# A change to a kernel

A Trainium2 kernel in raw Bass. Each change is traced through the code before it is run; then its result is given, and at the end why.

## The inputs

From the reference program:

~~~python
kernel_name = 'mk_adaln_ffn_d1_seqx_r8_489a11'
~~~

The reference program's inputs, by name, type and shape:

~~~text
x: float32 [8, 128, 256]
cond_2048: float32 [8, 256]
L0_cond_ada_w: float32 [256, 1536]
L0_cond_ada_b: float32 [1536]
L0_cond_qkv_w: float32 [256, 6144]
L0_cond_qkv_b: float32 [6144]
L0_cond_out_w: float32 [2048, 256]
L0_cond_out_b: float32 [256]
L0_cond_ffn_w1: float32 [256, 1024]
L0_cond_ffn_b1: float32 [1024]
L0_cond_ffn_w2: float32 [1024, 256]
L0_cond_ffn_b2: float32 [256]
L0_ffn_W_fc: float32 [1024, 256]
L0_ffn_W_proj: float32 [256, 1024]
~~~

## The kernel

This version passes the check below. Parts that the changes do not touch are left out, as marked.

~~~python
from contextlib import ExitStack
import concourse.bass as bass
from concourse import mybir
F32 = mybir.dt.float32
F32R = mybir.dt.float32r
BF16 = mybir.dt.bfloat16
ALU = mybir.AluOpType
ACT = mybir.ActivationFunctionType
AX = mybir.AxisListType
P = 128
B = 8
D = 256
KD = D // P
H = 16
HG = 4
NG = H // HG
SQ = 4
NQ = B // SQ
TQ = SQ * P
HID = 1024
NC = HID // P
UG = NQ * HG
NU = NG * UG
GROUP = 64
SCALE = float(P) ** -0.5
LN_EPS = 1e-6
RMS_EPS = 2.0 ** -23
CLIP = 172 * 2.0 ** -34
HALF_UP = 257.0 / 512.0
SHIFT1, SCALE1, GATE1, SHIFT2, SCALE2, GATE2 = (KD * n for n in range(6))
# ... lines 31 to 36 left out
BQ, BK, BV, BS, BO, BY = 0, 1, 2, 3, 4, 6
def adaln_block(nc, x, cond, ada_w, ada_b, qkv_w, qkv_b, out_w, out_b, ffn_w1, ffn_b1, ffn_w2, ffn_b2,
                w_fc, w_proj, out):
    ctx = ExitStack()
    with ctx:
        def sb(name, shape, dt=F32):
            return ctx.enter_context(nc.sbuf_tensor(name, shape, dt))
        def sem(name):
            return ctx.enter_context(nc.semaphore(name))
        xt = sb("xt", [P, B, D])
        xr = sb("xr", [P, B, D])
        yT = sb("yT", [P, KD, B * P])
        xfull = sb("xfull", [P, KD, TQ])
        x_hi = sb("x_hi", [P, KD, B * P], F32R)
        x_lo = sb("x_lo", [P, KD, B * P], F32R)
        raw_qk = sb("raw_qk", [P, 2 * KD, HG * P])
        raw_v = sb("raw_v", [P, KD, HG * P])
        raw_o = sb("raw_o", [P, HG, D])
        raw_w2 = sb("raw_w2", [P, NC * D // 2])
        wqk_hi = sb("wqk_hi", [P, 2 * KD, HG * P], F32R)
        wqk_lo = sb("wqk_lo", [P, 2 * KD, HG * P], F32R)
        wv_hi = sb("wv_hi", [P, KD, HG * P], F32R)
        wv_lo = sb("wv_lo", [P, KD, HG * P], F32R)
        wo_hi = sb("wo_hi", [P, HG, D], F32R)
        wo_lo = sb("wo_lo", [P, HG, D], F32R)
        w1_hi = sb("w1_hi", [P, KD * HID], F32R)
        w1_lo = sb("w1_lo", [P, KD * HID], F32R)
        w2_hi = sb("w2_hi", [P, NC * D], F32R)
        w2_lo = sb("w2_lo", [P, NC * D], F32R)
        v_hi = sb("v_hi", [P, B, HG * P], F32R)
        v_lo = sb("v_lo", [P, B, HG * P], F32R)
        q_hi = sb("q_hi", [P, TQ], F32R)
        q_lo = sb("q_lo", [P, TQ], F32R)
        k_hi = sb("k_hi", [P, TQ], F32R)
        k_lo = sb("k_lo", [P, TQ], F32R)
        prob = sb("prob", [P, 2, SQ, P])
        p_split = sb("p_split", [P, SQ, 2, P], F32R)
        o_hi = sb("o_hi", [P, TQ], F32R)
        o_lo = sb("o_lo", [P, TQ], F32R)
# ... lines 76 to 79 left out
        hbuf = sb("hbuf", [P, 2, TQ])
# ... lines 81 to 93 left out
        ident = sb("ident", [P, P])
        ident_bf = sb("ident_bf", [P, P], BF16)
        neg_half = sb("neg_half", [P, SQ])
        stats = sb("stats", [P, 2 * B, 6])
# ... lines 98 to 104 stand in the diff
        rows = t_up[:, :].bitcast(F32)
        crow, arow, brow = rows[0:B, 0:D], rows[0:NA, D:D + P], rows[0:NBIAS - NA, D + P:D + 2 * P]
# ... lines 107 to 116 stand in the diff
        bank += [pv_pair[:, 0:TQ], pv_pair[:, TQ:2 * TQ]]
        bank += [ctx.enter_context(nc.psum_tensor(f"bank{n}", [P, TQ], F32)) for n in range(BY, 8)]
        pv_main, pv_rest = (pv_pair[:, :].rearrange("p (s x t) -> p s x t", s=SQ, x=2)[:, :, n, :] for n in range(2))
        cond_in, arow_in, bias_in, ada1_in, ada2_in = (
            sem(n) for n in ("cond_in", "arow_in", "bias_in", "ada1_in", "ada2_in"))
        x_in = [sem(f"x{n}_in") for n in range(NQ)]
        wqk_in, wv_in, wo_in, tern_in = sem("wqk_in"), sem("wv_in"), sem("wo_in"), sem("tern_in")
        w1_in, w2_in, out_done_dma = sem("w1_in"), sem("w2_in"), sem("out_stored")
        zeroed, ident_set, half_set = sem("zeroed"), sem("ident_set"), sem("half_set")
# ... lines 126 to 129 left out
        mod_a, mod_d, xs_hi, xs_lo = sem("mod_a"), sem("mod_d"), sem("xs_hi"), sem("xs_lo")
        wqk_h, wqk_l, wv_h, wv_l, wo_h, wo_l = (
            sem(n) for n in ("wqk_h", "wqk_l", "wv_h", "wv_l", "wo_h", "wo_l"))
        w1_h, w1_l, w2_h, w2_l = (sem(n) for n in ("w1_h", "w1_l", "w2_h", "w2_l"))
        q_mm, k_mm, s_mm, t_mm, v_mm, pv_mm, out_mm = (
            sem(n) for n in ("q_mm", "k_mm", "s_mm", "t_mm", "v_mm", "pv_mm", "out_mm"))
        q_h, k_h, exp_done, p_h, o_h, v_h = (sem(n) for n in ("q_h", "k_h", "exp_done", "p_h", "o_h", "v_h"))
        o_main = sem("o_main")
        max_done, nb_done, rinv_done, q_l, k_l, p_l, o_l, v_l, y_acc = (
            sem(n) for n in ("max_done", "nb_done", "rinv_done", "q_l", "k_l", "p_l", "o_l", "v_l", "y_acc"))
        norm_done = sem("norm_done")
        t_cast, t_summed, t_scaled, t_thrd, t_cmp, t_q, t_done = (
            sem(n) for n in ("t_cast", "t_summed", "t_scaled", "t_thrd", "t_cmp", "t_q", "t_done"))
        gated, gt_mm, xr_done, xrt_mm, xrT_done = (
            sem(n) for n in ("gated", "gt_mm", "xr_done", "xrt_mm", "xrT_done"))
# ... lines 145 to 153 stand in the diff
        w2_v = ffn_w2.rearrange("(n c p) d -> n p c d", n=2, p=P)
        fc_v = w_fc.rearrange("(g n p) d -> g p n d", g=NG, p=P)
        proj_v = w_proj.rearrange("(m p) (g c) -> g p m c", p=P, g=NG)
        V_AT = {1: (4, 5), 2: (6, 7), 5: (0, 1), 6: (2, 3)}
        W1_AT = {4: (0, 1), 5: (2,), 6: (3,)}
        W2_AT = {2: 0, 3: 1, 6: 2, 7: 3}
# ... lines 160 to 162 left out
        def group_units(G, js, last=False):
            for j in js:
                g, jj = (G, j) if j < UG else (G + 1, j - UG)
                vs = V_AT.get(jj, ())
                if last and jj in (5, 6):
                    vs = ()
# ... lines 169 to 174 stand in the diff
            sp.dma_start(crow, cond).then_inc(cond_in, 16)
            sp.dma_start(arow, ada_b.rearrange("(n p) -> n p", p=P)).then_inc(arow_in, 16)
            sp.dma_start(ada_w1, ada_w[:, 0:2 * D].rearrange("(k p) n -> p k n", p=P)).then_inc(ada1_in, 16)
            sp.dma_start(xt[:, SQ:B, :], x[SQ:B].rearrange("b t d -> t b d")).then_inc(x_in[1], 16)
            for s in range(2):
                sp.dma_start(raw_qk[:, s * KD:(s + 1) * KD, :], qkv_v[0, s]).then_inc(wqk_in, 16)
# ... lines 181 to 215 left out
        def _(pool):
# ... lines 217 to 235 left out
            def w2_lo_part(n):
                s, r = slice(n * TQ, (n + 1) * TQ), slice(n % 2 * TQ, (n % 2 + 1) * TQ)
                lo_part(w2_lo[:, s], raw_w2[:, r], w2_hi[:, s], w2_h, n + 1, w2_l)
            def rstd_of(e):
                s = slice(e * SQ, (e + 1) * SQ)
                pool.wait_ge(mv_done, e + 1)
                nc.gpsimd.tensor_scalar(var_eps[:, s], mv[:, s, 1], LN_EPS, 1.0, ALU.add, ALU.mult).then_inc(ve_done, 1)
                if e == 0:
                    pool.wait_ge(half_set, 1)
                pool.wait_ge(ve_done, e + 1)
                nc.gpsimd.tensor_tensor(rstd[:, s], var_eps[:, s], neg_half[:, :], ALU.pow).then_inc(rstd_done, 1)
            def normalise(i, j):
                pool.wait_ge(rinv_done, i + 1)
                e = prob[:, j % 2, :, :]
                nc.gpsimd.tensor_tensor(e, e, rinv[:, j % 2, :].unsqueeze(2).broadcast_to([P, SQ, P]),
                                        ALU.mult).then_inc(norm_done, 1)
# ... lines 252 to 254 left out
            def ternary_values(G):
                pool.wait_ge(t_q, G + 1)
                dst = t_w[:, G, :] if isinstance(G, int) else t_w[:, bass.ds(G, 1), :].rearrange("p g n -> p (g n)")
                nc.gpsimd.tensor_tensor(dst.rearrange("p (s c) -> p s c", c=GROUP),
                                        t_up[:, :].rearrange("p (s c) -> p s c", c=GROUP),
                                        t_scale[:, :].unsqueeze(2).broadcast_to([P, NS, GROUP]), ALU.mult).then_inc(t_done, 1)
            def unit(G, j, last=False):
                normalise(UG * G + j, j)
                if j == 0:
                    wqk_lo_part(3, HG * G + 4)
                if j == 1:
                    wo_lo_part(0, 2 * G + 1)
# ... lines 267 to 277 stand in the diff
                if j == 5:
                    wqk_lo_part(0, HG * G + HG + 1)
                    wqk_lo_part(1, HG * G + HG + 2)
                if j == 6:
                    wqk_lo_part(2, HG * G + HG + 3)
# ... lines 283 to 291 left out
            with pool.Fori(0, NG - 1) as G:
                for g, j, _, _ in group_units(G, range(2, UG + 2)):
                    unit(g, j)
                    if j == 0:
                        ternary_signs(G)
                    if j == 1:
# ... lines 298 to 318 stand in the diff
                nc.scalar.activation(hi, raw, ACT.Copy).then_inc(hi_sem, 1)
            def wv_hi_part(k, loaded):
# ... lines 321 to 328 left out
            def modulate(e, shift, scale, src):
                quad = e % NQ
                act.wait_ge(xt_done, e + 1)
                act.wait_ge(ada_ready, 1 if e < NQ else 2)
                if e >= 1:
                    act.wait_ge(xs_lo, KD * e)
                for s in range(SQ):
                    b = quad * SQ + s
                    m = nc.scalar.activation(xfull[:, 0, s * P:(s + 1) * P], src[0][:, s * P:(s + 1) * P], ACT.Identity,
                                             bias=ada[:, shift, b:b + 1], scale=ada[:, scale, b:b + 1])
                m.then_inc(mod_a, 1)
                act.wait_ge(mod_a, e + 1)
                hi_part(x_hi[:, 0, cols(quad)], xfull[:, 0, :], xs_hi)
                act.wait_ge(mod_d, e + 1)
                hi_part(x_hi[:, 1, cols(quad)], xfull[:, 1, :], xs_hi)
# ... lines 344 to 357 left out
            def unit(G, j, vs, more, last=False):
# ... lines 359 to 362 left out
                for s in range(SQ):
                    e = nc.scalar.activation(prob[:, j % 2, s, :], bank[BS][:, s * P:(s + 1) * P], ACT.Exp,
                                             bias=nbias[:, j % 2, s:s + 1], scale=SCALE,
                                             accum_out=rowsum[:, j % 2, s:s + 1])
# ... lines 367 to 426 left out
            p_hi_part(NU - 1)
            def copy_xrT(quad):
                act.wait_ge(xrt_mm, quad + 1)
# ... lines 430 to 436 stand in the diff
                n = NC * quad + c
# ... lines 438 to 444 stand in the diff
            def x3_hi(quad):
                for k in range(KD):
                    act.wait_ge(x3_done, KD * quad + k + 1)
# ... lines 448 to 455 stand in the diff
                    x3_hi(0)
# ... lines 457 to 487 stand in the diff
            dve.wait_ge(ident_set, 1)
            nc.vector.tensor_copy(ident_bf[:, :], ident[:, :]).then_inc(ident_set, 1)
            def stats_of(e, src):
                quad = e % NQ
                for s in range(SQ):
                    m = nc.vector.bn_stats(stats[:, e * SQ + s, :], src[:, quad * SQ + s, :])
                m.then_inc(st_done, 1)
                dve.wait_ge(st_done, e + 1)
                for s in range(SQ):
                    m = nc.vector.bn_aggr(mv[:, e * SQ + s, :], stats[:, e * SQ + s, :])
                m.then_inc(mv_done, 1)
            def normalise(e, src):
                quad = e % NQ
                dve.wait_ge(mv_done, e + 1)
                dve.wait_ge(rstd_done, e + 1)
# ... lines 503 to 512 stand in the diff
                quad = e % NQ
                dve.wait_ge(xt_done, e + 1)
                dve.wait_ge(ada_ready, 1 if e < NQ else 2)
                if e:
                    dve.wait_ge(xs_lo, KD * e)
                for s in range(SQ):
                    b = quad * SQ + s
                    m = nc.vector.tensor_scalar(xfull[:, 1, s * P:(s + 1) * P], src[1][:, s * P:(s + 1) * P],
                                                ada[:, scale + 1, b:b + 1], ada[:, shift + 1, b:b + 1], ALU.mult, ALU.add)
                m.then_inc(mod_d, 1)
                dve.wait_ge(mod_d, e + 1)
                split_lo(quad, KD * e)
# ... lines 525 to 529 left out
            def biased_lo(lo, psum, at, hi, ready, count, lo_sem):
                dve.wait_ge(ready, count)
                nc.vector.scalar_tensor_tensor(out=lo[:, :], in0=psum[:, :], scalar=bias[:, bass.ds(at, 1)],
                                               in1=hi[:, :].bitcast(F32), op0=ALU.add, op1=ALU.subtract).then_inc(lo_sem, 1)
            def plain_lo(lo, psum, hi, ready, count, lo_sem):
                dve.wait_ge(ready, count)
                nc.vector.tensor_tensor(lo, psum, hi.bitcast(F32), ALU.subtract).then_inc(lo_sem, 1)
            def v_lo_part(b, count, src=BV):
# ... lines 538 to 549 stand in the diff
                nc.vector.tensor_tensor(lo, pv_rest, left, ALU.add).then_inc(o_l, 1)
            def before(G, j, n):
                return (G, j - n) if j >= n else (G - 1, UG + j - n)
            def accumulate(i, G, quad, last=False):
                dve.wait_ge(out_mm, i + 1)
                dve.wait_ge(y_acc, NQ * G + quad + 1)
# ... lines 556 to 571 left out
            def ternary_scale(G):
# ... lines 573 to 578 left out
                nc.vector.tensor_scalar(t_thr[:, :], t_scale[:, :], HALF_UP, None, ALU.mult).then_inc(t_thrd, 1)
            def ternary_compare(G, sign):
                dve.wait_ge(t_thrd, G + 1)
                w = t_bf[:, :].rearrange("p (s c) -> p s c", c=GROUP)
                dst = (t_up if sign > 0 else t_dn)[:, :].rearrange("p (s c) -> p s c", c=GROUP)
                nc.vector.scalar_tensor_tensor(out=dst, in0=w, scalar=float(sign), in1=t_thr[:, :].unsqueeze(2).broadcast_to([P, NS, GROUP]),
                                               op0=ALU.mult, op1=ALU.is_gt).then_inc(t_cmp, 1)
            def add_residual(quad):
# ... lines 587 to 596 stand in the diff
                dve.wait_ge(s_mm, i + 1)
                nc.vector.tensor_reduce(negmax[:, j % 2, :], bank[BS][:, :].rearrange("p (s t) -> p s t", s=SQ),
                                        axis=AX.X, op=ALU.max, negate=True).then_inc(max_done, 1)
                dve.wait_ge(max_done, i + 1)
                nc.vector.tensor_scalar(nbias[:, j % 2, :], negmax[:, j % 2, :], SCALE, None, ALU.mult).then_inc(nb_done, 1)
                if not isinstance(i, int) or i >= 2:
# ... lines 603 to 615 stand in the diff
                if j == 5:
# ... lines 617 to 624 stand in the diff
                    ternary_compare(G, 1 if j == 4 else -1)
                if vs:
                    v_lo_part(vs[1], v_count(G, j, 1), BQ)
# ... lines 628 to 630 left out
            nc.vector.tensor_copy(condT[:, :, :], bank[7][:, 0:KD * B].rearrange("p (k b) -> p k b", k=KD)).then_inc(small_cp, 1)
# ... lines 632 to 658 left out
            with dve.Fori(0, NG - 1) as G:
                for g, j, vs, more in group_units(G, range(2, UG + 2)):
                    unit(g, j, vs, more)
            for g, j, vs, more in group_units(NG - 1, range(2, UG), last=True):
# ... lines 663 to 671 stand in the diff
                plain_lo(v_lo[:, c, :], hbuf[:, n % 2, :], v_hi[:, c, :], h_h, n + 1, h_l)
            def x3_steps(quad):
                def gate(c):
                    def step():
                        if c == 0:
                            dve.wait_ge(f2_mm, quad + 1)
                            dve.wait_ge(xs_lo, KD * (4 + quad))
# ... lines 679 to 683 left out
                def residual(c):
                    def step():
                        dve.wait_ge(f2_gated, KD * quad + c + 1)
                        dve.wait_ge(xrT_done, quad + 1)
                        nc.vector.tensor_tensor(xfull[:, c, :], xfull[:, c, :], yT[:, c, cols(quad)], ALU.add).then_inc(x3_done, 1)
                    return step
# ... lines 690 to 702 stand in the diff
                if c == 0:
# ... lines 704 to 706 left out
                if c == 2:
                    residual0()
# ... lines 709 to 729 stand in the diff
                for n, (ah, al, bh, bl) in enumerate(terms):
                    nc.tensor.matmul(dst, ah, bh, start=start and n == 0, stop=False)
                    nc.tensor.matmul(dst, ah, bl, start=False, stop=False)
                    m = nc.tensor.matmul(dst, al, bh, start=False, stop=stop and n == len(terms) - 1)
                return m
# ... lines 735 to 772 left out
            def out_product(G, j):
                a, quad = j % HG, j // HG
                pe.wait_ge(o_l, UG * G + j + 1)
                pe.wait_ge(wo_l, 2 * G + 1 + a // 2)
                if a == 0:
                    pe.wait_ge(y_acc, NQ * G + quad + 1)
                for c in range(KD):
                    m = split_mm(bank[BY + c][:, :], [(wo_hi[:, a, c * P:(c + 1) * P], wo_lo[:, a, c * P:(c + 1) * P],
                                                       o_hi[:, :], o_lo[:, :])], start=a == 0, stop=a == HG - 1)
# ... lines 782 to 788 stand in the diff
                scores(i, known and i == 0)
                if not known or i >= 1:
                    transpose_p(i - 1, (j - 1) % 2, None if blocks is None else blocks - 1)
                if more:
                    if blocks is not None:
                        pe.wait_ge(v_l, blocks)
                    qk_products(*((G, j + 1) if j < UG - 1 else (G + 1, 0)))
                if extra:
                    extra()
                VG = G + 1 if j in (5, 6) else G
                if vs:
                    pe.wait_ge(p_l, i)
# ... lines 801 to 808 stand in the diff
            pe.wait_ge(ident_set, 1)
# ... lines 810 to 814 left out
            nc.tensor.transpose(bank[6][:, 0:NA], arow, ident[0:NA, 0:NA]).then_inc(small_t, 1)
            def ada_product(c0, c1, w):
                for c in range(c0, c1):
                    for k in range(KD):
                        m = nc.tensor.matmul(bank[5][:, c * B:(c + 1) * B], w[:, k, (c - c0) * P:(c - c0 + 1) * P],
                                             condT[:, k, :], start=k == 0, stop=k == KD - 1)
# ... lines 821 to 829 stand in the diff
            ada_product(0, GATE1, ada_w1)
# ... lines 831 to 834 left out
            nc.tensor.transpose(bank[4][:, 0:NBIAS - NA], brow, ident[0:NBIAS - NA, 0:NBIAS - NA]).then_inc(small_t, 1)
            pe.wait_ge(xs_lo, KD)
# ... lines 837 to 851 left out
            with pe.Fori(0, NG - 1) as G:
                for g, j, vs, more in group_units(G, range(2, UG + 2)):
                    unit(g, j, vs, more)
            def transpose_y(quad):
# ... lines 856 to 862 stand in the diff
                pe.wait_ge(xr_done, quad + 1)
                for c in range(KD):
# ... lines 865 to 973 stand in the diff
_OUTS = [((8, 128, 256), 'float32')]
# ... lines 975 to 991 left out
~~~

## The check

Each version is built for the chip and then run in the instruction-level simulator with its race detector on. The run must end, and the outputs must be finite and agree with the reference within bounds. A version can fail by a data race, a semaphore race, a deadlock, NaN or inf, wrong values, a read of memory that it has not written, or a refusal by the build. The simulator fills memory that was never written with NaN and refuses most reads of bytes that still belong to an earlier tile.

## Change 1, to the kernel above

~~~diff
--- before.py
+++ after.py
@@ -98,7 +98,7 @@
         mv = sb("mv", [P, 2 * B, 2])
         var_eps = sb("var_eps", [P, 2 * B])
         rstd = sb("rstd", [P, 2 * B])
-        ssq = sb("ssq", [P, B, 2])
+        ones = sb("ones", [P, 2], F32R)
         ms = sb("ms", [P, B])
         rms = sb("rms", [P, B])
         xn = prob[:, :, :, :].rearrange("p a s t -> p (a s t)").rearrange("p (s d) -> p s d", s=SQ)
@@ -107,10 +107,18 @@
         ada_w1 = hbuf[:, :, :]
         ada_w2 = xr[:, :, :].rearrange("p (k a) d -> p k (a d)", k=KD)
         raw_w1 = raw_qk[:, :, :].rearrange("p a b -> p (a b)")
-        relu = raw_qk[:, :, :]
+        xn2 = raw_qk[:, 2:4, :].rearrange("p a b -> p (a b)").rearrange("p (s d) -> p s d", s=SQ)
+        relu = raw_w2[:, :].rearrange("p (n t) -> p n t", n=2)
+        h2 = raw_qk[:, 0:2, :]
+        h2_sum = raw_qk[:, 2:4, :]
+        h2_hi, h2_lo = (q_hi, k_hi), (q_lo, k_lo)
+        w1_chunks, wv_chunks, wo_chunks = (
+            tuple(t.rearrange("p (c t) -> p c t", t=TQ) for t in (hi, lo)) for hi, lo in (
+                (w1_hi[:, :], w1_lo[:, :]),
+                (wv_hi[:, :, :].rearrange("p a b -> p (a b)"), wv_lo[:, :, :].rearrange("p a b -> p (a b)")),
+                (wo_hi[:, :, :].rearrange("p a b -> p (a b)"), wo_lo[:, :, :].rearrange("p a b -> p (a b)"))))
         w1T = wqk_hi[:, :, :].rearrange("p a b -> p (a b)")
         w2T = wqk_lo[:, :, :].rearrange("p a b -> p (a b)")
-        junk = hbuf
         pv_left = hbuf[:, 0, :]
         bank = [ctx.enter_context(nc.psum_tensor(f"bank{n}", [P, TQ], F32)) for n in range(BO)]
         pv_pair = ctx.enter_context(nc.psum_tensor("pv_pair", [P, 2 * TQ], F32))
@@ -145,9 +153,10 @@
         f1_mm, gelu_done, h_h, h_l, f2_mm, f2_gated, x3_done = (
             sem(n) for n in ("f1_mm", "gelu_done", "h_h", "h_l", "f2_mm", "f2_gated", "x3_done"))
         wt_mm, wt_cp = sem("wt_mm"), sem("wt_cp")
-        z_mm, relu_done, sq_done, ssq_done, ht_mm, ht_h, ht_l, y3_mm, fin = (
-            sem(n) for n in ("z_mm", "relu_done", "sq_done", "ssq_done", "ht_mm", "ht_h", "ht_l", "y3_mm", "fin"))
-        ms_done, me_done, rms_done = sem("ms_done"), sem("me_done"), sem("rms_done")
+        relu_done = sem("relu_done")
+        z_mm, r_done, r_h, r_l, sq_done, sq_sum, sum_h, sum_l, sum_mm, y3_mm, fin = (
+            sem(n) for n in ("z_mm", "r_done", "r_h", "r_l", "sq_done", "sq_sum", "sum_h", "sum_l", "sum_mm", "y3_mm", "fin"))
+        ones_set, ms_done, rms_done = sem("ones_set"), sem("ms_done"), sem("rms_done")
         block = ctx.enter_context(nc.Block())
         qkv_v = qkv_w.rearrange("(k p) (s g n) -> g s p k n", p=P, s=3, g=NG)
         out_v = out_w.rearrange("(g a p) d -> g p a d", g=NG, a=HG)
@@ -169,6 +178,12 @@
                 yield g, jj, vs, not (last and jj == UG - 1)
         def cols(quad, s=None):
             return slice(quad * TQ, (quad + 1) * TQ) if s is None else slice((quad * SQ + s) * P, (quad * SQ + s + 1) * P)
+        def hidden(quad, c):
+            if quad == 1:
+                return v_hi[:, c, :], v_lo[:, c, :]
+            if c < 4:
+                return tuple(t[:, c, :] for t in w1_chunks)
+            return tuple(t[:, c % 2, :] for t in (wv_chunks if c < 6 else wo_chunks))
         @block.sync
         def _(sp):
             sp.dma_start(xt[:, 0:SQ, :], x[0:SQ].rearrange("b t d -> t b d")).then_inc(x_in[0], 16)
@@ -267,11 +282,13 @@
                 if j == 2:
                     wo_lo_part(1, 2 * G + 2)
                 if last:
-                    if j in W2_AT:
-                        w2_lo_part(W2_AT[j])
                     if j in (4, 5, 6):
                         for n in W1_AT[j]:
                             w1_lo_part(n)
+                    if j == UG - 2:
+                        rstd_of(2)
+                    if j in W2_AT:
+                        w2_lo_part(W2_AT[j])
                     return
                 if j in (3, 4):
                     wv_lo_part(j - 3, KD * G + KD + j - 2)
@@ -298,21 +315,18 @@
                         ternary_values(G)
             for j in range(2, UG):
                 unit(NG - 1, j, last=True)
-            rstd_of(2)
             ternary_signs(NG - 1)
+            rstd_of(3)
             ternary_values(NG - 1)
-            rstd_of(3)
-            for b in range(B):
-                for n in range(2):
-                    pool.wait_ge(relu_done, 2 * b + n + 1)
-                    r = relu[:, 2 * (b % 2) + n, :]
-                    nc.gpsimd.tensor_tensor(r, r, r, ALU.mult).then_inc(sq_done, 1)
-                pool.wait_ge(ssq_done, 2 * b + 2)
-                nc.gpsimd.tensor_tensor(ms[:, b:b + 1], ssq[:, b, 0:1], ssq[:, b, 1:2], ALU.add).then_inc(ms_done, 1)
-                pool.wait_ge(ms_done, b + 1)
-                nc.gpsimd.tensor_scalar(ms[:, b:b + 1], ms[:, b:b + 1], 1.0 / HID, RMS_EPS, ALU.mult, ALU.add).then_inc(me_done, 1)
-                pool.wait_ge(me_done, b + 1)
-                nc.gpsimd.tensor_tensor(rms[:, b:b + 1], ms[:, b:b + 1], neg_half[:, 0:1], ALU.pow).then_inc(rms_done, 1)
+            for quad in range(NQ):
+                for c in range(1, NC):
+                    pool.wait_ge(sq_done, NC * quad + c + 1)
+                    if c > 1:
+                        pool.wait_ge(sq_sum, (NC - 1) * quad + c - 1)
+                    nc.gpsimd.tensor_tensor(h2_sum[:, quad, :], h2_sum[:, quad, :], h2[:, c % 2, :], ALU.add).then_inc(sq_sum, 1)
+                pool.wait_ge(ms_done, quad + 1)
+                nc.gpsimd.tensor_tensor(rms[:, quad * SQ:(quad + 1) * SQ], ms[:, quad * SQ:(quad + 1) * SQ], neg_half[:, :],
+                                        ALU.pow).then_inc(rms_done, 1)
         @block.scalar
         def _(act):
             def hi_part(hi, raw, hi_sem):
@@ -430,7 +444,6 @@
                 for c in range(KD):
                     m = nc.scalar.activation(yT[:, c, cols(quad)], bank[2 + c][:, :], ACT.Copy)
                 m.then_inc(xrT_done, 1)
-            copy_xrT(0)
             modulate(2, SHIFT2, SCALE2, bank[0:2])
             o_hi_part(NG - 1, UG - 1)
             def ffn1_gelu(quad, c):
@@ -438,7 +451,7 @@
                 act.wait_ge(f1_mm, n + 1)
                 if n >= 2:
                     act.wait_ge(h_l, n - 1)
-                nc.scalar.activation(hbuf[:, n % 2, :], bank[BO + n % 2][:, :], ACT.Gelu,
+                nc.scalar.activation(hbuf[:, n % 2, :], bank[n % 2][:, :], ACT.Gelu,
                                      bias=bias[:, F1B + c:F1B + c + 1]).then_inc(gelu_done, 1)
                 act.wait_ge(gelu_done, n + 1)
                 hi_part(v_hi[:, c, :], hbuf[:, n % 2, :], h_h)
@@ -448,8 +461,12 @@
                     hi_part(x_hi[:, k, cols(quad)], xfull[:, k, :], xs_hi)
             for c in range(NC):
                 ffn1_gelu(0, c)
-            modulate(3, SHIFT2, SCALE2, bank[0:2])
+                if c == 6:
+                    copy_xrT(0)
+            modulate(3, SHIFT2, SCALE2, bank[BO:BO + 2])
             copy_xrT(1)
+            act.wait_ge(half_set, 1)
+            nc.scalar.activation(ones[:, :], neg_half[:, 0:2], ACT.Copy, scale=-2.0).then_inc(ones_set, 1)
             for c in range(NC):
                 ffn1_gelu(1, c)
                 if c == 4:
@@ -457,31 +474,42 @@
             for n in range(4):
                 act.wait_ge(wt_mm, n + 1)
                 dst = (w1T, w2T)[n // 2]
-                hi_part(dst[:, (n % 2) * HID:(n % 2 + 1) * HID], bank[n][:, :].bitcast(BF16), wt_cp)
-            def relu_of(b):
-                for n in range(2):
-                    act.wait_ge(z_mm, 2 * b + n + 1)
-                    if b >= 2:
-                        act.wait_ge(ht_mm, b - 1)
-                        act.wait_ge(ssq_done, 2 * b - 2)
-                    nc.scalar.activation(relu[:, 2 * (b % 2) + n, :], bank[2 * (b % 2) + n][:, :],
-                                         ACT.Relu).then_inc(relu_done, 1)
-            def sum_squares(b):
-                for n in range(2):
-                    act.wait_ge(sq_done, 2 * b + n + 1)
-                    if 2 * b + n >= 1:
-                        act.wait_ge(ssq_done, 2 * b + n)
-                    nc.scalar.activation(junk[:, n, :], relu[:, 2 * (b % 2) + n, :], ACT.Square,
-                                         accum_out=ssq[:, b, n:n + 1]).then_inc(ssq_done, 1)
-            relu_of(0)
+                hi_part(dst[:, (n % 2) * HID:(n % 2 + 1) * HID], bank[2 + n][:, :].bitcast(BF16), wt_cp)
+            def relu_of(quad, c):
+                n = NC * quad + c
+                act.wait_ge(z_mm, n + 1)
+                if n >= 2:
+                    act.wait_ge(r_done, n - 1)
+                nc.scalar.activation(relu[:, n % 2, :], bank[n % 2][:, :], ACT.Relu).then_inc(relu_done, 1)
+            def ternary_hidden(quad, c):
+                n = NC * quad + c
+                act.wait_ge(r_done, n + 1)
+                hi_part(hidden(quad, c)[0], hbuf[:, n % 2, :], r_h)
+                if c:
+                    if c > 2:
+                        act.wait_ge(sq_sum, (NC - 1) * quad + c - 2)
+                    elif quad:
+                        act.wait_ge(sq_sum, (NC - 1) * quad)
+                    dst = h2[:, c % 2, :]
+                else:
+                    dst = h2_sum[:, quad, :]
+                nc.scalar.activation(dst, hbuf[:, n % 2, :], ACT.Square).then_inc(sq_done, 1)
+            def sum_hi(quad):
+                act.wait_ge(sq_sum, (NC - 1) * (quad + 1))
+                hi_part(h2_hi[quad][:, :], h2_sum[:, quad, :], sum_h)
+            relu_of(0, 0)
+            for c in range(NC):
+                if c + 1 < NC:
+                    relu_of(0, c + 1)
+                ternary_hidden(0, c)
             x3_hi(1)
-            for b in range(B):
-                if b + 1 < B:
-                    relu_of(b + 1)
-                sum_squares(b)
-                act.wait_ge(ht_mm, b + 1)
-                for n in range(2):
-                    hi_part(v_hi[:, 2 * (b % 2) + n, :], bank[BO + n][:, :], ht_h)
+            sum_hi(0)
+            relu_of(1, 0)
+            for c in range(NC):
+                if c + 1 < NC:
+                    relu_of(1, c + 1)
+                ternary_hidden(1, c)
+            sum_hi(1)
         @block.vector
         def _(dve):
             nc.vector.memset(yT[:, :, :], 0.0).then_inc(y_acc, 1)
@@ -503,10 +531,11 @@
                 if e:
                     dve.wait_ge(xt_done, e)
                 if e == NQ:
-                    dve.wait_ge(t_mm, NU)
+                    dve.wait_ge(w1_l, 4)
+                xn_e = xn if e < NQ else xn2
                 for s in range(SQ):
                     n = e * SQ + s
-                    m = nc.vector.tensor_scalar(xn[:, s, :], src[:, quad * SQ + s, :], mv[:, n, 0:1], rstd[:, n:n + 1],
+                    m = nc.vector.tensor_scalar(xn_e[:, s, :], src[:, quad * SQ + s, :], mv[:, n, 0:1], rstd[:, n:n + 1],
                                                 ALU.subtract, ALU.mult)
                 m.then_inc(xn_done, 1)
             def modulate(e, shift, scale, src):
@@ -538,12 +567,12 @@
                 plain_lo(v_lo[:, b, :], bank[src][:, :], v_hi[:, b, :], v_h, count, v_l)
             def p_lo_part(i):
                 plain_lo(p_split[:, :, 1, :], bank[BV][:, :].rearrange("p (s t) -> p s t", s=SQ), p_split[:, :, 0, :], p_h, i + 1, p_l)
-            def o_lo_part(G, j):
+            def o_lo_part(G, j, left=pv_left):
                 i = UG * G + j
                 dve.wait_ge(o_h, i + 1)
                 if not isinstance(i, int) or i:
                     dve.wait_ge(o_l, i)
-                left, hi, lo = (t.rearrange("p (s t) -> p s t", s=SQ) for t in (pv_left, o_hi[:, :], o_lo[:, :]))
+                left, hi, lo = (t.rearrange("p (s t) -> p s t", s=SQ) for t in (left, o_hi[:, :], o_lo[:, :]))
                 nc.vector.scalar_tensor_tensor(out=left, in0=pv_main, scalar=bias[:, bass.ds(HG * G + VB + j % HG, 1)],
                                                in1=hi.bitcast(F32), op0=ALU.add, op1=ALU.subtract).then_inc(o_main, 1)
                 dve.wait_ge(o_main, i + 1)
@@ -587,10 +616,9 @@
                 dve.wait_ge(gt_mm, quad + 1)
                 for n in range(2):
                     s = slice(quad * SQ + 2 * n, quad * SQ + 2 * n + 2)
-                    m = nc.vector.tensor_tensor(xr[:, s, :].rearrange("p s d -> p (s d)"), bank[n][:, :],
+                    m = nc.vector.tensor_tensor(xr[:, s, :].rearrange("p s d -> p (s d)"), bank[BO + n][:, :],
                                                 xt[:, s, :].rearrange("p s d -> p (s d)"), ALU.add)
                 m.then_inc(xr_done, 1)
-                dve.wait_ge(xr_done, quad + 1)
             def unit(G, j, vs, more, last=False):
                 i = UG * G + j
                 first = isinstance(i, int) and i == 0
@@ -603,13 +631,13 @@
                     o_lo_part(*before(G, j, 2))
                 if not first:
                     p_lo_part(i - 1)
-                if last and j == UG - 1:
-                    add_residual(0)
                 dve.wait_ge(exp_done, i + 1)
                 nc.vector.reciprocal(rinv[:, j % 2, :], rowsum[:, j % 2, :]).then_inc(rinv_done, 1)
                 if more:
                     G1, j1 = (G, j + 1) if j < UG - 1 else (G + 1, 0)
                     biased_lo(q_lo, bank[BQ], HG * G1 + QB + j1 % HG, q_hi, q_h, i + 2, q_l)
+                    if last and j == UG - 2:
+                        add_residual(0)
                     biased_lo(k_lo, bank[BK], HG * G1 + KB + j1 % HG, k_hi, k_h, i + 2, k_l)
                 if vs:
                     v_lo_part(vs[0], v_count(G, j, 0))
@@ -617,8 +645,11 @@
                     accumulate(i - 2, G, 0, last)
                 if j == 1 and not (isinstance(G, int) and G == 0):
                     accumulate(i - 2, G - 1, 1)
+                if last and j == UG - 2:
+                    dve.wait_ge(xr_done, 1)
+                    stats_of(2, xr)
                 if last and j == UG - 1:
-                    stats_of(2, xr)
+                    normalise(2, xr)
                 if j == 3:
                     ternary_scale(G)
                 if j in (4, 7):
@@ -663,9 +694,8 @@
                 unit(g, j, vs, more, last=True)
             p_lo_part(NU - 1)
             o_lo_part(NG - 1, UG - 2)
-            normalise(2, xr)
             modulate(2, SHIFT2, SCALE2, bank[0:2])
-            o_lo_part(NG - 1, UG - 1)
+            o_lo_part(NG - 1, UG - 1, h2[:, 0, :])
             accumulate(NU - 1, NG - 1, 1, last=True)
             def h_lo_part(quad, c):
                 n = NC * quad + c
@@ -690,13 +720,13 @@
                 return gate(0), gate(1), residual(0), residual(1)
             for c in range(NC):
                 h_lo_part(0, c)
-                if c == 0:
+                if c == 2:
                     add_residual(1)
-                if c == 2:
+                    dve.wait_ge(xr_done, 2)
                     stats_of(3, xr)
                 if c == 5:
                     normalise(3, xr)
-            modulate(3, SHIFT2, SCALE2, bank[0:2])
+            modulate(3, SHIFT2, SCALE2, bank[BO:BO + 2])
             gate0, gate1, residual0, residual1 = x3_steps(0)
             for c in range(NC):
                 h_lo_part(1, c)
@@ -709,21 +739,58 @@
                     residual1()
                 if c == 5:
                     split_lo(0, KD * 4)
+            def ternary_r(quad, c):
+                n = NC * quad + c
+                r = relu[:, n % 2, :]
+                dve.wait_ge(relu_done, n + 1)
+                if n >= 2:
+                    dve.wait_ge(sq_done, n - 1)
+                    dve.wait_ge(r_l, n - 1)
+                else:
+                    dve.wait_ge(h_l, 2 * NC - 1 + n)
+                nc.vector.tensor_tensor(hbuf[:, n % 2, :], r, r, ALU.mult).then_inc(r_done, 1)
+            def ternary_r_lo(quad, c):
+                n = NC * quad + c
+                hi, lo = hidden(quad, c)
+                plain_lo(lo, hbuf[:, n % 2, :], hi, r_h, n + 1, r_l)
+            def sum_lo(quad):
+                plain_lo(h2_lo[quad][:, :], h2_sum[:, quad, :], h2_hi[quad][:, :], sum_h, quad + 1, sum_l)
+            def mean_squares(quad):
+                dve.wait_ge(sum_mm, quad + 1)
+                nc.vector.tensor_scalar(ms[:, quad * SQ:(quad + 1) * SQ],
+                                        bank[BY + quad][:, 0:2 * SQ].rearrange("p (s x) -> p s x", x=2)[:, :, 0],
+                                        1.0 / HID, RMS_EPS, ALU.mult, ALU.add).then_inc(ms_done, 1)
+            def finish(b):
+                dve.wait_ge(y3_mm, b + 1)
+                dve.wait_ge(rms_done, b // SQ + 1)
+                nc.vector.scalar_tensor_tensor(out=xr[:, b, :], in0=bank[2 + b % SQ][:, 0:D], scalar=rms[:, b:b + 1],
+                                               in1=xt[:, b, :], op0=ALU.mult, op1=ALU.add).then_inc(fin, 1)
+            for c in range(NC):
+                ternary_r(0, c)
+                if c:
+                    ternary_r_lo(0, c - 1)
+            ternary_r_lo(0, NC - 1)
             for step in x3_steps(1):
                 step()
             split_lo(1, KD * 5)
-            def finish(b):
-                dve.wait_ge(y3_mm, b + 1)
-                dve.wait_ge(rms_done, b + 1)
-                nc.vector.scalar_tensor_tensor(out=xr[:, b, :], in0=bank[BY + b % 2][:, 0:D], scalar=rms[:, b:b + 1],
-                                               in1=xt[:, b, :], op0=ALU.mult, op1=ALU.add).then_inc(fin, 1)
-            for b in range(B):
-                for n in range(2):
-                    p = 2 * (b % 2) + n
-                    plain_lo(v_lo[:, p, :], bank[BO + n][:, :], v_hi[:, p, :], ht_h, 2 * b + n + 1, ht_l)
-                if b:
-                    finish(b - 1)
-            finish(B - 1)
+            for c in range(NC):
+                ternary_r(1, c)
+                if c:
+                    ternary_r_lo(1, c - 1)
+                if c == 1:
+                    sum_lo(0)
+                if c == 3:
+                    mean_squares(0)
+                if c == 5:
+                    finish(0)
+                    finish(1)
+            ternary_r_lo(1, NC - 1)
+            finish(2)
+            finish(3)
+            sum_lo(1)
+            mean_squares(1)
+            for b in range(SQ, B):
+                finish(b)
         @block.tensor
         def _(pe):
             def split_mm(dst, terms, start=True, stop=True):
@@ -782,7 +849,7 @@
                 m.then_inc(out_mm, 1)
             def before(G, j, n):
                 return (G, j - n) if j >= n else (G - 1, UG + j - n)
-            def unit(G, j, vs, more, extra=None):
+            def unit(G, j, vs, more, extra=None, after_pv=None):
                 i = UG * G + j
                 known = isinstance(i, int)
                 blocks = UG * G + SQ + {2: 2, 3: 4, 6: 6, 7: 8}[j] if j in ((2, 3) if known and G == NG - 1 else (2, 3, 6, 7)) else None
@@ -801,8 +868,12 @@
                     v_block(VG, vs[0])
                 if not known or i >= 2:
                     out_product(*before(G, j, 2))
+                if extra:
+                    pe.wait_ge(xr_done, 1)
                 if not known or i >= 1:
                     pv(*before(G, j, 1))
+                if after_pv:
+                    after_pv()
                 if vs:
                     pe.wait_ge(q_l, i + 2)
                     v_block(VG, vs[1], BQ)
@@ -821,9 +892,10 @@
                 m.then_inc(ada_mm, 1)
             def transpose_x(e, dst):
                 pe.wait_ge(xn_done, e + 1)
+                src = xn if e < NQ else xn2
                 for k in range(KD):
                     for s in range(SQ):
-                        m = nc.tensor.transpose(dst[k][:, s * P:(s + 1) * P], xn[:, s, k * P:(k + 1) * P], ident[:, :])
+                        m = nc.tensor.transpose(dst[k][:, s * P:(s + 1) * P], src[:, s, k * P:(k + 1) * P], ident[:, :])
                 m.then_inc(xt_done, 1)
             pe.wait_ge(small_cp, 1)
             pe.wait_ge(ada1_in, 16)
@@ -856,7 +928,7 @@
                 pe.wait_ge(gated, quad + 1)
                 for s in range(SQ):
                     for c in range(KD):
-                        m = nc.tensor.transpose(bank[s // 2][:, (s % 2) * D + c * P:(s % 2) * D + (c + 1) * P],
+                        m = nc.tensor.transpose(bank[BO + s // 2][:, (s % 2) * D + c * P:(s % 2) * D + (c + 1) * P],
                                                 yT[:, c, cols(quad, s)], ident[:, :])
                 m.then_inc(gt_mm, 1)
             def transpose_xr(quad):
@@ -865,109 +937,125 @@
                     for s in range(SQ):
                         m = nc.tensor.transpose(bank[2 + c][:, s * P:(s + 1) * P], xr[:, quad * SQ + s, c * P:(c + 1) * P], ident[:, :])
                 m.then_inc(xrt_mm, 1)
+            def transpose_y0():
+                pe.wait_ge(o_l, NU - 3)
+                transpose_y(0)
             for g, j, vs, more in group_units(NG - 1, range(2, UG), last=True):
-                unit(g, j, vs, more, extra=(lambda: transpose_y(0)) if j == UG - 1 else None)
+                unit(g, j, vs, more, extra=transpose_y0 if j == UG - 2 else None,
+                     after_pv=(lambda: transpose_x(2, bank[0:2])) if j == UG - 1 else None)
             transpose_p(NU - 1, 1)
             out_product(NG - 1, UG - 2)
             pv(NG - 1, UG - 1)
-            transpose_xr(0)
-            transpose_x(2, bank[0:2])
-            out_product(NG - 1, UG - 1)
             def ffn1(quad, c):
                 n = NC * quad + c
                 if n >= 2:
                     pe.wait_ge(gelu_done, n - 1)
-                split_mm(bank[BO + n % 2][:, :],
+                split_mm(bank[n % 2][:, :],
                          [(w1_hi[:, k * HID + c * P:k * HID + (c + 1) * P], w1_lo[:, k * HID + c * P:k * HID + (c + 1) * P],
                            x_hi[:, k, cols(quad)], x_lo[:, k, cols(quad)]) for k in range(KD)]).then_inc(f1_mm, 1)
+            def ffn2_chunk(quad, n, c):
+                if c == 0:
+                    pe.wait_ge(h_l, NC * quad + n + 1)
+                w = slice(n * D + c * P, n * D + (c + 1) * P)
+                m = split_mm(bank[BY + c][:, :], [(w2_hi[:, w], w2_lo[:, w], v_hi[:, n, :], v_lo[:, n, :])],
+                             start=n == 0, stop=n == NC - 1)
+                if n == NC - 1 and c == KD - 1:
+                    m.then_inc(f2_mm, 1)
             def ffn2(quad, c):
                 for n in range(NC):
-                    if c == 0:
-                        pe.wait_ge(h_l, NC * quad + n + 1)
-                    w = slice(n * D + c * P, n * D + (c + 1) * P)
-                    m = split_mm(bank[BY + c][:, :], [(w2_hi[:, w], w2_lo[:, w], v_hi[:, n, :], v_lo[:, n, :])],
-                                 start=n == 0, stop=n == NC - 1)
-                if c == KD - 1:
-                    m.then_inc(f2_mm, 1)
+                    ffn2_chunk(quad, n, c)
             pe.wait_ge(xs_lo, 3 * KD)
             pe.wait_ge(w1_l, 4)
-            pe.wait_ge(o_l, NU)
             for c in range(NC):
                 ffn1(0, c)
-                if c == 2:
+                if c == 0:
+                    out_product(NG - 1, UG - 1)
+                if c == 5:
+                    transpose_xr(0)
+                if c == 3:
                     transpose_y(1)
             pe.wait_ge(w2_l, 4)
             pe.wait_ge(y_acc, NQ * NG + 1)
-            transpose_x(3, bank[0:2])
+            ffn2(0, 0)
+            pe.wait_ge(xr_done, 2)
+            transpose_x(3, bank[BO:BO + 2])
             pe.wait_ge(xrT_done, 1)
             transpose_xr(1)
-            for c in range(KD):
-                ffn2(0, c)
+            ffn2(0, 1)
             pe.wait_ge(xs_lo, 4 * KD)
-            for c in range(NC):
-                ffn1(1, c)
-            pe.wait_ge(t_done, NG)
-            pe.wait_ge(ident_set, 2)
-            pe.wait_ge(xrT_done, 2)
             fc = t_w[:, :, 0:PIECE].rearrange("p g (n d) -> p g n d", n=2)
             proj = t_w[:, :, PIECE:2 * PIECE].rearrange("p g (m c) -> p g m c", m=2)
-            for k in range(KD):
-                dst = bank[k][:, :].bitcast(BF16)
+            def transpose_fc(k):
+                dst = bank[2 + k][:, :].bitcast(BF16)
                 for c in range(NC):
                     m = nc.tensor.transpose(dst[:, c * P:(c + 1) * P], fc[:, c // 2, c % 2, k * P:(k + 1) * P], ident_bf[:, :])
                 m.then_inc(wt_mm, 1)
-            for half in range(2):
-                dst = bank[2 + half][:, :].bitcast(BF16)
+            def transpose_proj(half):
+                dst = bank[4 + half][:, :].bitcast(BF16)
                 for c in range(NC // 2):
                     n = half * (NC // 2) + c
                     for mm in range(KD):
                         m = nc.tensor.transpose(dst[:, c * D + mm * P:c * D + (mm + 1) * P],
                                                 proj[:, n // 2, mm, (n % 2) * P:(n % 2 + 1) * P], ident_bf[:, :])
                 m.then_inc(wt_mm, 1)
+            for c in range(NC):
+                ffn1(1, c)
+                if c == 3:
+                    pe.wait_ge(t_done, NG)
+                    pe.wait_ge(ident_set, 2)
+                    pe.wait_ge(xrT_done, 2)
+                if c in (3, 4):
+                    transpose_fc(c - 3)
+                if c in (5, 6):
+                    transpose_proj(c - 5)
+            def ternary1(quad, c):
+                n = NC * quad + c
+                if n >= 2:
+                    pe.wait_ge(relu_done, n - 1)
+                for k in range(KD):
+                    w = w1T[:, k * HID + c * P:k * HID + (c + 1) * P]
+                    for part in (x_hi, x_lo):
+                        m = nc.tensor.matmul(bank[n % 2][:, :], w, part[:, k, cols(quad)],
+                                             start=k == 0 and part is x_hi, stop=k == KD - 1 and part is x_lo)
+                m.then_inc(z_mm, 1)
+            def ternary2(quad, c, seqs):
+                pe.wait_ge(r_l, NC * quad + c + 1)
+                for s in seqs:
+                    if quad and c == 0:
+                        pe.wait_ge(fin, s + 1)
+                    for n, part in enumerate(hidden(quad, c)):
+                        m = nc.tensor.matmul(bank[2 + s][:, 0:D], part[:, s * P:(s + 1) * P], w2T[:, c * D:(c + 1) * D],
+                                             start=c == 0 and n == 0, stop=c == NC - 1 and n == 1)
+                    if c == NC - 1:
+                        m.then_inc(y3_mm, 1)
+            def sum_squares(quad):
+                pe.wait_ge(sum_l, quad + 1)
+                for s in range(SQ):
+                    for n, part in enumerate((h2_hi[quad], h2_lo[quad])):
+                        m = nc.tensor.matmul(bank[BY + quad][:, 2 * s:2 * s + 2], part[:, s * P:(s + 1) * P], ones[:, :],
+                                             start=n == 0, stop=n == 1)
+                m.then_inc(sum_mm, 1)
             pe.wait_ge(x3_done, KD)
-            for c in range(KD):
-                ffn2(1, c)
-            def ternary1(b):
-                quad = b // SQ
-                if b % SQ == 0:
-                    pe.wait_ge(xs_lo, KD * (5 + quad))
-                if b >= 2:
-                    pe.wait_ge(relu_done, 2 * b - 2)
-                for n in range(2):
-                    dst = bank[2 * (b % 2) + n]
-                    for k in range(KD):
-                        w = w1T[:, k * HID + n * TQ:k * HID + (n + 1) * TQ]
-                        for part in (x_hi, x_lo):
-                            m = nc.tensor.matmul(dst[:, :], part[:, k, b * P:(b + 1) * P], w,
-                                                 start=k == 0 and part is x_hi, stop=k == KD - 1 and part is x_lo)
-                    m.then_inc(z_mm, 1)
-            def transpose_h(b):
-                pe.wait_ge(sq_done, 2 * b + 2)
-                if b:
-                    pe.wait_ge(ht_l, 2 * b)
-                for c in range(NC):
-                    m = nc.tensor.transpose(bank[BO + c // 4][:, (c % 4) * P:(c % 4 + 1) * P],
-                                            relu[:, 2 * (b % 2) + c // 4, (c % 4) * P:(c % 4 + 1) * P], ident[:, :])
-                m.then_inc(ht_mm, 1)
-            def ternary2(b):
-                pe.wait_ge(ht_l, 2 * b + 2)
-                if b >= 2:
-                    pe.wait_ge(fin, b - 1)
-                for c in range(NC):
-                    for part in (v_hi, v_lo):
-                        m = nc.tensor.matmul(bank[BY + b % 2][:, 0:D],
-                                             part[:, 2 * (b % 2) + c // 4, (c % 4) * P:(c % 4 + 1) * P], w2T[:, c * D:(c + 1) * D],
-                                             start=c == 0 and part is v_hi, stop=c == NC - 1 and part is v_lo)
-                m.then_inc(y3_mm, 1)
+            pe.wait_ge(xs_lo, 5 * KD)
             pe.wait_ge(wt_cp, 4)
-            ternary1(0)
-            for b in range(B):
-                if b + 1 < B:
-                    ternary1(b + 1)
-                transpose_h(b)
-                if b:
-                    ternary2(b - 1)
-            ternary2(B - 1)
+            pe.wait_ge(gelu_done, 2 * NC)
+            for n in range(NC):
+                ffn2_chunk(1, n, 0)
+                ffn2_chunk(1, n, 1)
+                ternary1(0, n)
+            for c in range(NC):
+                ternary2(0, c, range(0, 2))
+            pe.wait_ge(xs_lo, 6 * KD)
+            pe.wait_ge(ones_set, 1)
+            for c in range(NC):
+                ternary1(1, c)
+                ternary2(0, c, range(2, 4))
+                if c == 2:
+                    sum_squares(0)
+            for c in range(NC - 1):
+                ternary2(1, c, range(SQ))
+            sum_squares(1)
+            ternary2(1, NC - 1, range(SQ))
 _INS = ['x', 'cond_2048', 'L0_cond_ada_w', 'L0_cond_ada_b', 'L0_cond_qkv_w', 'L0_cond_qkv_b', 'L0_cond_out_w',
         'L0_cond_out_b', 'L0_cond_ffn_w1', 'L0_cond_ffn_b1', 'L0_cond_ffn_w2', 'L0_cond_ffn_b2',
         'L0_ffn_W_fc', 'L0_ffn_W_proj']
~~~

### Trace

1. Hunks in the diff's order.
- Buffers: `ssq` becomes `ones` [P,2] F32R; `xn2`, `h2`, `h2_sum` are views of `raw_qk`; `relu` moves to `raw_w2`; hidden chunks alias `w1_*`, `wv_*`, `wo_*`; `junk` goes.
- Semaphores: `r_*`, `sq_sum`, `sum_*`, `ones_set` added; `ht_*`, `ssq_done`, `me_done` removed. `hidden()` is added.
- Pool: `rstd_of(2)` moves into unit 6, `rstd_of(3)` ahead of `ternary_values`; a new sum loop.
- ACT: `copy_xrT` moved, gelu on banks 0/1, `ones`, weight copies from banks 2-5, transposed ternary layout.
- DVE: `add_residual(0)` and `stats_of(2)` in unit 6, `normalise(2)` in unit 7, residual through banks 4/5, new tail.
- PE: `transpose_y0` in unit 6, `transpose_x(2)` after `pv`, ffn1 on banks 0/1, interleaved tail.

2. Shapes. `raw_qk` is 4×512 floats, so `xn2` = rows 2:4 = 1024 = 4×256. `raw_w2` is 8·256/2 = 1024 = 2×512. `w1_hi` is 2048, four chunks; `wv` and `wo` are 1024, two each: c = 0..3, 4..5, 6..7 fit. `ones` is 8 bytes against 64 for `ssq`.

3. Unit 6, last group (i=30). Does `transpose_y0` close a cycle? PE issues scores(30), transpose_p(29), qk products for 31, then waits `o_l` >= NU-3 = 29. DVE unit 6 does `o_lo_part(*before(G, j, 2))`, i=28, which makes `o_l` 29 and needs `o_h` 29, itself behind pv(28), issued in PE unit 5. DVE reaches `add_residual(0)` after q_lo, which needs `q_h` 32; those products precede `extra`. So `gt_mm` 1 arrives, then `xr_done` 1, and PE passes `pe.wait_ge(xr_done, 1)` before pv(29). ACT's unit order is left out, as is the body producing `gated`.

4. Banks 4/5 in that unit: pv(28) is read by o_hi and o_lo; `o_l` 29 follows `o_h` 29. Transposes then write, DVE reads them, and `xr_done` 1 precedes pv(29). No two engines share the bank at once.

5. `rstd_of(2)` on Pool, unit 6, waits `mv_done` 3, which DVE makes at its unit 6 end. Does DVE need a later Pool result before that? It needs p_lo(29), which rests on Pool's earlier norm(29), and k_lo; Pool's norm(30) precedes and waits only `rinv_done` 31, which DVE gives before `add_residual(0)`. `dve.wait_ge(w1_l, 4)` in `normalise(2)` is fed by parts in Pool units 4-6, before `rstd_of(2)`. No cycle.

6. `xn2` overlays `raw_w1`. Its readers are the hi copies and the lo parts; `w1_l` 4 covers the latter, and each lo part takes the matching hi semaphore as an argument. The same wait covers `h2[:, 0, :]` used as `left` for the last o_lo. That move also keeps `hbuf` clear, since the gelu may by then be writing it.

7. `transpose_x(2)` writes banks 0/1 after `xn_done` 3. DVE made that after q_lo and k_lo of 31, each behind `q_h`/`k_h` 32, so both readers are finished. ffn1(0,0) rewrites bank 0 behind `xs_lo` 6, after both modulate reads.

8. First ffn1 round. `out_product(31)` waits `o_l` 32: DVE and ACT do it right after modulate(2), before any h part. `transpose_y(1)` at c=3 needs `gated` 2 from the accumulate, ahead of h_lo. DVE stops at c=2 for `gt_mm` 2; PE's ffn1(0,3) needs only `gelu_done` 2, and gelu 2 needs `h_l` 1. It drains. `transpose_xr(0)` at c=5 writes banks 2/3, free since `p_l` 32; ACT copies after gelu 6. Pool's rstd_of(3) needs `mv_done` 4, given at DVE c=2, and DVE's c=5 normalise gets it.

9. ffn2(0,0) uses bank 6 after `y_acc` 9 = 1+8. transpose_x(3) writes banks 4/5 after `xr_done` 2. The fc transposes go to banks 2/3 after `xrT_done` 2; proj goes to banks 4/5 after `xs_lo` 8, when modulate(3) has read them.

10. Ternary round 0. PE waits `gelu_done` 16 before bank 0. relu n=2 waits `r_done` 1; ternary_r n=2 waits `sq_done` 1 and `r_l` 1; n=0 waits `h_l` 15 and n=1 waits 16. Hidden c=3 waits `sq_sum` 1, the add that read `h2[:,1]`; c=7 waits 5, the add of c=5. Overwriting `w1_hi` starts after `z_mm` 1, issued after every ffn1; the Trainium skill says on its TensorE page that matmuls start and complete in program order, so its readers are done. `raw_w2` is free since PE passed `w2_l` 4.

11. Round 1 is the tightest place. Pool stands at `ms_done` 1 before its quad 1 adds, while ACT hidden(1,3) waits `sq_sum` 8. DVE gives `ms_done` at c=3: it needs `relu_done` 12 and `r_h` 11. relu(1,3) is issued before hidden(1,2), and hidden(1,2) waits `r_done` 11, which DVE gives at c=2, and of `sq_sum` only 7. PE ternary1(1,3) follows `sum_squares(0)`, whose `sum_l` 1 comes at DVE c=1 from `relu_done` 10 and `r_h` 9; PE has by then issued n=0..10. `sum_mm` 1 therefore precedes, and DVE reaches `mean_squares(0)`. The ring opens.

12. finish(0), finish(1) at c=5 need `y3_mm` 2, made before the quad 1 loop, and `rms_done` 1. ternary2(1,0) waits `fin` 1..4; finish(2), (3) need `y3_mm` 4 from c=7 of quad 0, issued earlier. `sum_squares(1)` needs `sum_l` 2, after fin 4. finish 4..7 need `rms_done` 2. All counts are reached.

13. Bank 6 for `sum_squares(0)`: ffn2(1) was read by the gates, behind `xs_lo` 12. Four groups in one bank each use start; the Trainium skill's PSUM page says that flag clears bits and not data, and earlier groups are complete, so columns survive. Interleaved ternary2 groups use separate banks.

14. Values: `ones` = -0.5·-2 = 1 behind `half_set`. r = relu², Square gives r², added over eight chunks and summed over partitions by the ones product: the mean square per token, as the removed code computed. `w1T[:, k*HID + c*P]` as stationary gives hidden on partitions, and ternary2 takes it so without a transpose. The first h2_sum write (c=0) precedes Pool's read at `sq_done` 2. Pool touches no PSUM; DVE reads the sums.

15. No fault was found. The riskiest access is the pv bank pair lent to `transpose_y0`, closed by `pe.wait_ge(o_l, NU - 3)` and `pe.wait_ge(xr_done, 1)`; next is the round 1 ring of step 11. The left-out ACT unit and SP store lines remain a residual risk. A pass is forecast.

Verdict before the run: it passes the check (chance of passing: 83 in 100).

### Result

The version passed the check.

## Why change 1 passed

A near version failed with a data race:

~~~text
RaceCondition: Single-core race (core 0)
WRITE(hbuf) without proper synchronization with prior op READ(hbuf) which is DVE instruction #389, but this WRITE is only synchronized with DVE instructions through #387.
Prior Instruction I-1756 : DVE TensorTensor wait:S[o_main]>=32 out=[dt.float32r@o_lo_set:[[512, 128], [1, 512]]] in=[dt.float32@pv_pair_set+128:[[1024, 128], [256, 4], [1, 128]], dt.float32@hbuf_set:[[1024, 128], [1, 512]]] op=AluOpType.add  update:S[o_l]++1
[cut]
~~~

From that version to this one (the hunks that bear on the fault; 4 others are left out):

~~~diff
--- before.py
+++ after.py
@@ -568,10 +568,10 @@
             def p_lo_part(i):
                 plain_lo(p_split[:, :, 1, :], bank[BV][:, :].rearrange("p (s t) -> p s t", s=SQ), p_split[:, :, 0, :], p_h, i + 1, p_l)
-            def o_lo_part(G, j):
+            def o_lo_part(G, j, left=pv_left):
                 i = UG * G + j
                 dve.wait_ge(o_h, i + 1)
                 if not isinstance(i, int) or i:
                     dve.wait_ge(o_l, i)
-                left, hi, lo = (t.rearrange("p (s t) -> p s t", s=SQ) for t in (pv_left, o_hi[:, :], o_lo[:, :]))
+                left, hi, lo = (t.rearrange("p (s t) -> p s t", s=SQ) for t in (left, o_hi[:, :], o_lo[:, :]))
                 nc.vector.scalar_tensor_tensor(out=left, in0=pv_main, scalar=bias[:, bass.ds(HG * G + VB + j % HG, 1)],
                                                in1=hi.bitcast(F32), op0=ALU.add, op1=ALU.subtract).then_inc(o_main, 1)
@@ -696,5 +696,5 @@
             o_lo_part(NG - 1, UG - 2)
             modulate(2, SHIFT2, SCALE2, bank[0:2])
-            o_lo_part(NG - 1, UG - 1)
+            o_lo_part(NG - 1, UG - 1, h2[:, 0, :])
             accumulate(NU - 1, NG - 1, 1, last=True)
             def h_lo_part(quad, c):
~~~

The easiest place to break is the scratch of the last `o_lo_part`. The change drops `pe.wait_ge(o_l, NU)` from before the first `ffn1` and moves `out_product(NG - 1, UG - 1)`, which waits for the same count, behind `ffn1(0, 0)`. Those waits protected the scratch in the kernel before the change: with either of them ahead of the first `ffn1`, `f1_mm` 1 implied `o_l` 32. Now `ffn1(0, 0)` waits for `xs_lo` 6 and `w1_l` 4, and the first gelu only for `f1_mm` 1. DVE gives `xs_lo` 6 in `modulate(2, ...)`, before its last `o_lo_part`.

The near version still used `pv_left`, which is `hbuf[:, 0, :]`. The message names its reader: the DVE add at `o_main` 32 that raises `o_l`. The writer is cut off. It is likely the first gelu, since #389 comes two instructions after #387, as the second of the two ops of `o_lo_part` comes two after the last split.

`o_lo_part(NG - 1, UG - 1, h2[:, 0, :])` moves the scratch into `raw_qk`. DVE already passed `dve.wait_ge(w1_l, 4)` in `normalise(2, xr)`, so the Pool reads of `raw_w1` are over, and the Square that next writes that row comes far later. The rule is in the message: an overwrite must be ordered after the read, and a semaphore raised earlier in DVE's program does not order it.

On a chip. No chip run of this version is shown, and a pass in the simulator leaves that open.

The trace in hindsight. The forecast was right. Step 6 decided it: it gives both the wait that frees `h2[:, 0, :]` and the reason for the move, that "the gelu may by then be writing it". The near run bears that out. Step 15 ranked the pv banks lent to `transpose_y0` as riskier, while this message concerns `hbuf`.

The result settles, for the simulator, the ring of step 11 and the lent banks of steps 3 and 4. Steps 3, 7, 8, 9 and 13 lean on bodies left out, such as `split_lo`, `accumulate`, the gates and ACT's unit.

To carry over. When a change removes or moves a wait on one engine, list the scratch buffers whose reuse on other engines it ordered, and check that the semaphore left is raised after the last read of each.
